# A change to a kernel

A Trainium2 kernel in Tile. Each change is traced through the code before it is run; then its result is given, and at the end why.

## The inputs

The reference program's inputs, by name, type and shape:

~~~text
x: float32 [8, 32, 256, 256]
L0_conv_conv_w: float32 [32, 32]
L0_conv_conv_b: float32 [32]
L1_conv_weight: float32 [32, 32, 3, 3]
L2_conv_weight: float32 [32, 32, 3, 3]
L2_conv_bias: float32 [32]
L3_conv_pn_g: float32 [32]
L3_conv_pn_b: float32 [32]
L3_conv_k1_ln_g: float32 [16]
L3_conv_k1_ln_b: float32 [16]
L3_conv_k1_ws: float32 [16, 128]
L3_conv_k1_wb: float32 [16, 16]
L3_conv_k1_bb: float32 [16]
L3_conv_k2_ln_g: float32 [16]
L3_conv_k2_ln_b: float32 [16]
L3_conv_k2_ws: float32 [16, 128]
L3_conv_k2_wb: float32 [16, 16]
L3_conv_k2_bb: float32 [16]
L3_conv_k3_ln_g: float32 [32]
L3_conv_k3_ln_b: float32 [32]
L3_conv_k3_ws: float32 [32, 256]
L3_conv_k3_wb: float32 [32, 32]
L3_conv_k3_bb: float32 [32]
L3_conv_k4_ln_g: float32 [32]
L3_conv_k4_ln_b: float32 [32]
L3_conv_k4_ws: float32 [32, 256]
L3_conv_k4_wb: float32 [32, 32]
L3_conv_k4_bb: float32 [32]
~~~

## The kernel

This version passes the check below.

~~~python
from contextlib import ExitStack
import numpy as np
import concourse.bass as bass
import concourse.tile as tile
from concourse import bass_isa, mybir
from concourse._compat import with_exitstack
F32 = mybir.dt.float32
BF16 = mybir.dt.bfloat16
I32 = mybir.dt.int32
AF = mybir.ActivationFunctionType
ALU = mybir.AluOpType
AX = mybir.AxisListType
PSUM = bass.MemoryType.PSUM
DRAM = bass.MemoryType.DRAM
P = 128
C = 32
NQ = 4
H = W = 256
HB = H // NQ
R = 8
NCH = HB // R
CH = R * W
NH = 2
U = CH // NH
WH = W // NH
GRID = 8
DENOM = 4.0 / 7.0
EPS = 1e-5
QMAX = 127.0
ROUND = 12582912.0
QSCALE = 2.0**-7
SQRT2 = float(np.float32(np.sqrt(2.0)))
LN_EXP_SET = 6
PE_TAPS = 12
ACT_SQUARES = 2
B0, B2, PNG, PNB = range(4)
KCOL = 4
C32, J32, C16, J16, MG, MS, IDENT, ONES = range(8)
NMAT = 8
NSEL = 2 * C - 1 + 3 * C
@with_exitstack
def kernel_body(
    ctx: ExitStack,
    tc: tile.TileContext,
    x: bass.AP,
    cols: bass.AP,
    mats: bass.AP,
    sel: bass.AP,
    w0: bass.AP,
    w1_in: bass.AP,
    w1_out: bass.AP,
    w2: bass.AP,
    wk: bass.AP,
    out: bass.AP,
):
    nc = tc.nc
    nb = x.shape[0]
    nc.scalar.add_instruction(
        mybir.InstLoadActFuncSet(
            name=nc.get_next_instruction_name(),
            engine=mybir.EngineType.Activation,
            act_func_set_id=LN_EXP_SET,
        )
    )
    const = ctx.enter_context(tc.tile_pool(name="const", bufs=1))
    xpool = ctx.enter_context(tc.tile_pool(name="xpool", bufs=1))
    small = ctx.enter_context(tc.tile_pool(name="small", bufs=2))
    scratch = ctx.enter_context(tc.tile_pool(name="scratch", bufs=2, space=DRAM))
    def load_x(b):
        tiles = []
        for k in range(NCH):
            xk = xpool.tile([P, R, W], F32, tag=f"x{k}", name=f"x{k}_{b}")
            for q in range(NQ):
                r0 = q * HB + k * R
                nc.sync.dma_start(xk[q * C : (q + 1) * C], x[b, :, r0 : r0 + R, :])
            tiles.append(xk)
        return tiles
    def store_x(b, k, xk):
        for q in range(NQ):
            r0 = q * HB + k * R
            nc.sync.dma_start(out[b, :, r0 : r0 + R, :], xk[q * C : (q + 1) * C])
    cols_sb = const.tile([P, cols.shape[1]], F32, name="cols_sb")
    nc.sync.dma_start(cols_sb, cols)
    mats_sb = const.tile([P, NMAT, P], F32, name="mats_sb")
    nc.sync.dma_start(mats_sb, mats)
    w0_sb = const.tile([P, P], F32, name="w0_sb")
    nc.sync.dma_start(w0_sb, w0)
    xs = load_x(0)
    w2_sb = const.tile([P, 9, P], F32, name="w2_sb")
    nc.sync.dma_start(w2_sb, w2)
    wk_sb = const.tile([P, 4, GRID + 1, P], F32, name="wk_sb")
    nc.sync.dma_start(wk_sb, wk)
    def col(i):
        return cols_sb[:, i : i + 1]
    def mat(i):
        return mats_sb[:, i, :]
    eps_c = const.tile([P, 1], F32, name="eps_c")
    nc.vector.memset(eps_c, EPS)
    one_c = const.tile([P, 1], F32, name="one_c")
    nc.vector.memset(one_c, 1.0)
    kg = const.tile([P, 4], F32, name="kg")
    kb = const.tile([P, 4, GRID], F32, name="kb")
    for n in range(4):
        nc.vector.tensor_scalar(kg[:, n : n + 1], col(KCOL + 3 * n), 1.0 / DENOM, None, ALU.mult)
        for k in range(GRID):
            grid_k = float(np.float32(-2.0 + 4.0 * k / (GRID - 1)))
            nc.vector.tensor_scalar(
                kb[:, n, k : k + 1], col(KCOL + 3 * n + 1), grid_k, 1.0 / DENOM, ALU.subtract, ALU.mult
            )
    sel_b = const.tile([P, NSEL], BF16, name="sel_b")
    ones_b = const.tile([P, P], BF16, name="ones_b")
    w1q = const.tile([P, C * 9], F32, name="w1q")
    bias1 = const.tile([P, 1], F32, name="bias1")
    with tc.tile_pool(name="prep", bufs=1) as prep:
        sel_f = prep.tile([P, NSEL], F32, name="sel_f")
        nc.sync.dma_start(sel_f, sel)
        nc.vector.tensor_copy(sel_b, sel_f)
        nc.vector.tensor_copy(ones_b, mat(ONES))
        wi = prep.tile([P, C * 9], F32, name="wi")
        nc.sync.dma_start(wi, w1_in)
        wo = prep.tile([P, C * 9], F32, name="wo")
        nc.sync.dma_start(wo, w1_out)
        neg = prep.tile([P, C * 9], F32, name="neg")
        nc.vector.tensor_scalar(neg, wi, -1.0, None, ALU.mult)
        nc.vector.tensor_tensor(neg, neg, wi, ALU.max)
        top = prep.tile([P, 1], F32, name="top")
        nc.vector.tensor_reduce(top, neg, AX.X, ALU.max)
        s = prep.tile([P, 1], F32, name="s")
        nc.gpsimd.partition_all_reduce(s, top, P, bass_isa.ReduceOp.max)
        nc.vector.tensor_scalar(s, s, 1.0 / QMAX, 1e-8, ALU.mult, ALU.max)
        pw = prep.tile([P, 1], F32, name="pw")
        nc.vector.tensor_scalar(
            pw.bitcast(I32), s.bitcast(I32), 0x7F800000, None, ALU.bitwise_and
        )
        ipw = prep.tile([P, 1], F32, name="ipw")
        nc.vector.reciprocal(ipw, pw)
        up = prep.tile([P, 1], F32, name="up")
        nc.vector.tensor_scalar(up, s, ipw, SQRT2, ALU.mult, ALU.is_ge)
        nc.vector.tensor_scalar(up, up, -0.5, 1.0, ALU.mult, ALU.add)
        inv = prep.tile([P, 1], F32, name="inv")
        nc.vector.tensor_tensor(inv, ipw, up, ALU.mult)
        def quantise(dst, src):
            nc.vector.tensor_scalar(src, src, inv, QMAX, ALU.mult, ALU.min)
            nc.vector.tensor_scalar(src, src, -QMAX, ROUND, ALU.max, ALU.add)
            nc.vector.tensor_scalar(dst, src, ROUND, None, ALU.subtract)
        quantise(w1q, wi)
        quantise(wo, wo)
        nc.vector.tensor_reduce(bias1, wo, AX.X, ALU.add)
        nc.vector.tensor_scalar(bias1, bias1, QSCALE, None, ALU.mult)
    def new_stats(name):
        return small.tile([P, NCH, CH // 512, 6], F32, tag="stats", name=name)
    def add_stats(stats, k, xk):
        flat = xk.rearrange("p a b -> p (a b)")
        for i in range(CH // 512):
            nc.vector.bn_stats(stats[:, k, i, :], flat[:, i * 512 : (i + 1) * 512])
    def group_norm(stats, ps, name, tag="pt"):
        mv = small.tile([P, 2], F32, tag="mv", name=f"mv_{name}")
        nc.vector.bn_aggr(mv, stats.rearrange("p k i s -> p (k i s)"))
        p1 = ps.tile([P, 2], F32, tag=tag, name=f"p1_{name}")
        nc.tensor.matmul(p1, mat(MG), mv, start=True, stop=True)
        g = small.tile([P, 2], F32, tag="g", name=f"g_{name}")
        nc.vector.tensor_copy(g, p1)
        d = small.tile([P, 2], F32, tag="d", name=f"d_{name}")
        nc.vector.tensor_tensor(d, mv, g, ALU.subtract)
        nc.vector.tensor_tensor(d, d, d, ALU.mult)
        p2 = ps.tile([P, 2], F32, tag=tag, name=f"p2_{name}")
        nc.tensor.matmul(p2, mat(MG), d, start=True, stop=True)
        v = small.tile([P, 1], F32, tag="v", name=f"v_{name}")
        nc.vector.scalar_tensor_tensor(v, p2[:, 0:1], EPS, g[:, 1:2], ALU.add, ALU.add)
        rs = small.tile([P, 1], F32, tag="rs", name=f"rs_{name}")
        nc.scalar.activation(rs, v, AF.Ln)
        nc.scalar.activation(rs, rs, AF.Exp, scale=-0.5)
        t = small.tile([P, 1], F32, tag="t", name=f"t_{name}")
        nc.vector.tensor_tensor(t, rs, rs, ALU.mult)
        nc.vector.tensor_tensor(t, t, v, ALU.mult)
        nc.vector.tensor_scalar(t, t, -0.5, 1.5, ALU.mult, ALU.add)
        nc.vector.tensor_tensor(rs, rs, t, ALU.mult)
        return g[:, 0:1], rs
    def clear_pads(pad, n):
        rows, width = pad.shape[1:]
        nc.gpsimd.memset(pad[:, :, 0:n], 0.0)
        nc.gpsimd.memset(pad[:, :, width - n : width], 0.0)
        nc.gpsimd.memset(pad[0:C, 0:n, :], 0.0)
        nc.gpsimd.memset(pad[P - C : P, rows - n : rows, :], 0.0)
    def fill_halos(pad, n):
        rows = pad.shape[1]
        nc.sync.dma_start(pad[C:P, 0:n, :], pad[0 : P - C, rows - 2 * n : rows - n, :])
        nc.sync.dma_start(pad[0 : P - C, rows - n : rows, :], pad[C:P, n : 2 * n, :])
    def layer0(b, xs, stats):
        K, n = 5, 2
        with (
            tc.tile_pool(name="l0", bufs=1) as big,
            tc.tile_pool(name="l0s", bufs=2) as tmp,
            tc.tile_pool(name="l0p", bufs=2, space=PSUM) as ps,
        ):
            feat = big.tile([P, HB + 2 * n, W + 2 * n], F32, name=f"feat_{b}")
            clear_pads(feat, n)
            mean, rs = group_norm(stats, ps, f"0_{b}")
            for k in range(NCH):
                xn = tmp.tile([P, CH], F32, name=f"xn0_{b}_{k}", tag="xn0")
                nc.vector.tensor_scalar(
                    xn, xs[k].rearrange("p a b -> p (a b)"), mean, rs, ALU.subtract, ALU.mult
                )
                pt = ps.tile([P, CH // 512, 512], F32, tag="pt", name=f"pf_{b}_{k}")
                for i in range(CH // 512):
                    nc.tensor.matmul(
                        pt[:, i, :], w0_sb, xn[:, i * 512 : (i + 1) * 512], start=True, stop=True
                    )
                nc.scalar.activation(
                    feat[:, n + k * R : n + (k + 1) * R, n : n + W],
                    pt.rearrange("p i (a b) -> p (i a) b", b=W),
                    AF.Identity,
                    bias=col(B0),
                )
            fill_halos(feat, n)
            bins = [(i * H // K, -(-(i + 1) * H // K)) for i in range(K)]
            rowsum = big.tile([P, K, HB], F32, name=f"rowsum_{b}")
            for j, (s, e) in enumerate(bins):
                nc.vector.tensor_reduce(
                    rowsum[:, j, :], feat[:, n : n + HB, n + s : n + e], AX.X, ALU.add
                )
            part = big.tile([P, K, K], F32, name=f"part_{b}")
            nc.vector.memset(part, 0.0)
            for q in range(NQ):
                for i, (s, e) in enumerate(bins):
                    lo, hi = max(s - q * HB, 0), min(e - q * HB, HB)
                    if lo < hi:
                        rows = slice(q * C, (q + 1) * C)
                        nc.vector.tensor_reduce(
                            part[rows, i, :], rowsum[rows, :, lo:hi], AX.X, ALU.add
                        )
            pf = ps.tile([P, K * K], F32, tag="pt", name=f"pfilt_{b}")
            nc.tensor.matmul(
                pf, mat(MS), part.rearrange("p i j -> p (i j)"), start=True, stop=True
            )
            filt = big.tile([P, K * K], F32, name=f"filt_{b}")
            nc.vector.tensor_copy(filt, pf)
            diag = big.tile([P, PE_TAPS, P], F32, name=f"diag_{b}")
            for t in range(PE_TAPS):
                nc.vector.tensor_scalar(
                    diag[:, t, :], mat(IDENT), filt[:, t : t + 1], None, ALU.mult
                )
            stats = new_stats(f"stats1_{b}")
            for k in range(NCH):
                pt = ps.tile([P, CH // 512, 512], F32, tag="pt", name=f"pd_{b}_{k}")
                for t in range(PE_TAPS):
                    for i in range(CH // 512):
                        r0 = k * R + 2 * i + t // K
                        nc.tensor.matmul(
                            pt[:, i, :],
                            diag[:, t, :],
                            feat[:, r0 : r0 + 2, t % K : t % K + W],
                            start=(t == 0),
                            stop=(t == PE_TAPS - 1),
                        )
                for t in range(PE_TAPS, K * K):
                    r0 = k * R + t // K
                    nc.vector.scalar_tensor_tensor(
                        xs[k],
                        feat[:, r0 : r0 + R, t % K : t % K + W],
                        filt[:, t : t + 1],
                        xs[k],
                        ALU.mult,
                        ALU.add,
                    )
                xf = xs[k].rearrange("p a b -> p (a b)")
                nc.vector.tensor_tensor(xf, pt.rearrange("p i c -> p (i c)"), xf, ALU.add)
                add_stats(stats, k, xs[k])
            return stats
    def layer1(b, xs, stats):
        with (
            tc.tile_pool(name="l1", bufs=1) as big,
            tc.tile_pool(name="l1s", bufs=2) as tmp,
            tc.tile_pool(name="l1d", bufs=6) as dp,
            tc.tile_pool(name="l1p", bufs=2, space=PSUM) as ps,
        ):
            qx = big.tile([P, HB + 2, W + 2], BF16, name=f"qx_{b}")
            clear_pads(qx, 1)
            mean, rs = group_norm(stats, ps, f"1_{b}")
            rq = small.tile([P, 1], F32, tag="rq", name=f"rq_{b}")
            nc.vector.tensor_scalar(rq, rs, 1.0 / QSCALE, None, ALU.mult)
            for k in range(NCH):
                t = tmp.tile([P, R, W], F32, tag="t1", name=f"t1_{b}_{k}")
                nc.vector.tensor_scalar(t, xs[k], mean, rq, ALU.subtract, ALU.mult)
                nc.vector.tensor_scalar(t, t, QMAX, -QMAX, ALU.min, ALU.max)
                nc.vector.tensor_scalar(
                    qx[:, 1 + k * R : 1 + (k + 1) * R, 1 : 1 + W], t, ROUND, ROUND, ALU.add, ALU.subtract
                )
            fill_halos(qx, 1)
            stats = new_stats(f"stats2_{b}")
            for k in range(NCH):
                pt = ps.tile([P, CH // 512, 512], F32, tag="pt", name=f"pa_{b}_{k}")
                for t in range(9):
                    for i in range(CH // 512):
                        r0 = k * R + 2 * i + t // 3
                        nc.tensor.matmul(
                            pt[:, i, :],
                            ones_b,
                            qx[:, r0 : r0 + 2, t % 3 : t % 3 + W],
                            start=(t == 0),
                            stop=False,
                        )
                for o in range(C):
                    for t in range(9):
                        d = dp.tile([P, R, W + 2], BF16, tag="d", name=f"d_{b}_{k}_{o}_{t}")
                        r0 = k * R + t // 3
                        nc.vector.tensor_scalar(
                            d, qx[:, r0 : r0 + R, :], w1q[:, o * 9 + t : o * 9 + t + 1], None, ALU.max
                        )
                        for i in range(CH // 512):
                            nc.tensor.matmul(
                                pt[:, i, :],
                                sel_b[:, C - 1 - o : C - 1 - o + P],
                                d[:, 2 * i : 2 * i + 2, t % 3 : t % 3 + W],
                                start=False,
                                stop=(o == C - 1 and t == 8),
                            )
                xf = xs[k].rearrange("p a b -> p (a b)")
                nc.vector.scalar_tensor_tensor(
                    xf, pt.rearrange("p i c -> p (i c)"), bias1, xf, ALU.add, ALU.add
                )
                add_stats(stats, k, xs[k])
            return stats
    def layer2(b, xs, stats):
        with (
            tc.tile_pool(name="l2", bufs=1) as big,
            tc.tile_pool(name="l2p", bufs=2, space=PSUM) as ps,
        ):
            xn = big.tile([P, HB + 2, W + 2], F32, name=f"xn2_{b}")
            clear_pads(xn, 1)
            mean, rs = group_norm(stats, ps, f"2_{b}")
            for k in range(NCH):
                nc.vector.tensor_scalar(
                    xn[:, 1 + k * R : 1 + (k + 1) * R, 1 : 1 + W], xs[k], mean, rs, ALU.subtract, ALU.mult
                )
            fill_halos(xn, 1)
            stats = new_stats(f"stats3_{b}")
            for k in range(NCH):
                pt = ps.tile([P, CH // 512, 512], F32, tag="pt", name=f"pc_{b}_{k}")
                for t in range(9):
                    for i in range(CH // 512):
                        r0 = k * R + 2 * i + t // 3
                        nc.tensor.matmul(
                            pt[:, i, :],
                            w2_sb[:, t, :],
                            xn[:, r0 : r0 + 2, t % 3 : t % 3 + W],
                            start=(t == 0),
                            stop=(t == 8),
                        )
                xf = xs[k].rearrange("p a b -> p (a b)")
                nc.vector.scalar_tensor_tensor(
                    xf, pt.rearrange("p i c -> p (i c)"), col(B2), xf, ALU.add, ALU.add
                )
                add_stats(stats, k, xs[k])
            return stats
    def layer3(b, xs, stats):
        with (
            tc.tile_pool(name="l3", bufs=2) as sb,
            tc.tile_pool(name="l3p", bufs=1, space=PSUM) as ps,
        ):
            mean, rs = group_norm(stats, ps, f"3_{b}", tag="cen")
            def spans(t):
                return [t[:, i * 512 : (i + 1) * 512] for i in range(U // 512)]
            def normalise(src, centre, average, name):
                cen = ps.tile([P, U], F32, tag="cen", name=f"cen_{name}")
                for o, i in zip(spans(cen), spans(src)):
                    nc.tensor.matmul(o, mat(centre), i, start=True, stop=True)
                sq = sb.tile([P, U], F32, tag="sq", name=f"sq_{name}")
                nc.scalar.activation(sq, cen, AF.Square)
                yield None
                var = ps.tile([P, U], F32, tag="var", name=f"var_{name}")
                for o, i in zip(spans(var), spans(sq)):
                    nc.tensor.matmul(o, mat(average), i, start=True, stop=True)
                nc.scalar.activation(sq, var, AF.Ln, bias=eps_c)
                nc.scalar.activation(sq, sq, AF.Exp, scale=-0.5)
                ln = sb.tile([P, U], F32, tag="ln", name=f"ln_{name}", bufs=3)
                nc.vector.tensor_tensor(ln, cen, sq, ALU.mult)
                yield ln
            class Kan:
                def __init__(self, n, name):
                    self.n, self.name = n, name
                    self.mats = (C16, J16) if n < 2 else (C32, J32)
                def begin(self, src):
                    self.src = src
                    self.steps = normalise(src, *self.mats, self.name)
                    next(self.steps)
                def end(self):
                    self.ln = next(self.steps)
                    self.si = si = sb.tile([P, U], F32, tag="si", name=f"si_{self.name}")
                    nc.scalar.activation(si, self.src, AF.Abs)
                    nc.scalar.activation(si, si, AF.Exp, scale=-1.0)
                    nc.scalar.activation(si, si, AF.Ln, bias=one_c)
                    nc.vector.scalar_tensor_tensor(si, self.src, 0.0, si, ALU.min, ALU.subtract)
                    nc.scalar.activation(si, si, AF.Exp)
                    nc.gpsimd.tensor_tensor(si, si, self.src, ALU.mult)
                def main(self, between):
                    n, name = self.n, self.name
                    acc = ps.tile([P, U], F32, tag="acc", name=f"acc_{name}", bufs=2)
                    for k in range(GRID):
                        t = sb.tile([P, U], F32, tag="t", name=f"t_{name}_{k}", bufs=3)
                        if k < ACT_SQUARES:
                            nc.scalar.activation(
                                t, self.ln, AF.Square, bias=kb[:, n, k : k + 1], scale=kg[:, n : n + 1]
                            )
                        else:
                            nc.vector.tensor_scalar(
                                t, self.ln, kg[:, n : n + 1], kb[:, n, k : k + 1], ALU.mult, ALU.add
                            )
                            nc.vector.tensor_tensor(t, t, t, ALU.mult)
                        bas = sb.tile([P, U], F32, tag="bas", name=f"bas_{name}_{k}", bufs=3)
                        nc.scalar.activation(bas, t, AF.Exp, scale=-1.0)
                        for o, i in zip(spans(acc), spans(bas)):
                            nc.tensor.matmul(o, wk_sb[:, n, k, :], i, start=(k == 0), stop=False)
                        for step in between.get(k, ()):
                            step()
                    for o, i in zip(spans(acc), spans(self.si)):
                        nc.tensor.matmul(o, wk_sb[:, n, GRID, :], i, start=False, stop=True)
                    return acc
            def kbias(n):
                return col(KCOL + 3 * n + 2)
            def turned(scr):
                return scr.rearrange("(f r) (i w) -> (r i) f w", f=8, i=8)
            class Unit:
                def __init__(self, u):
                    self.k, self.h = divmod(u, NH)
                    self.name = f"{b}_{u}"
                    self.xv = xs[self.k][:, :, self.h * WH : (self.h + 1) * WH]
                    self.kans = [Kan(n, f"k{n + 1}_{self.name}") for n in range(4)]
                    self.back = []
                def enter(self):
                    name = self.name
                    self.xn = sb.tile([P, R, WH], F32, tag="xn", name=f"xn_{name}", bufs=1)
                    nc.vector.tensor_scalar(self.xn, self.xv, mean, rs, ALU.subtract, ALU.mult)
                    flat = self.xn.rearrange("p a b -> p (a b)")
                    self.steps = normalise(flat, C32, J32, f"pn_{name}")
                    next(self.steps)
                    nc.gpsimd.tensor_tensor(self.xv, self.xv, self.xn, ALU.add)
                def turn(self):
                    name = self.name
                    ln = next(self.steps)
                    self.y = y = sb.tile([P, U], F32, tag="y", name=f"y_{name}", bufs=3)
                    nc.vector.tensor_scalar(y, ln, col(PNG), col(PNB), ALU.mult, ALU.add)
                    yp = sb.tile([P, U], F32, tag="yp", name=f"yp_{name}", bufs=1)
                    nc.gpsimd.tensor_copy(
                        yp.rearrange("p (j i v) -> p j i v", j=8, i=R),
                        y.rearrange("p (i v j) -> p j i v", i=R, j=8),
                    )
                    self.turned = []
                    for d, t in (("a", y), ("d", yp)):
                        scr = scratch.tile([P, U], F32, tag=f"in_{d}", name=f"scr_{d}_{name}")
                        nc.sync.dma_start(scr, t)
                        yt = sb.tile([P, 8, WH], F32, tag="yt", name=f"yt_{d}_{name}", bufs=3)
                        nc.sync.dma_start(yt, turned(scr))
                        self.turned.append(yt.rearrange("p f w -> p (f w)"))
                def begin(self, n):
                    if n == 3:
                        a, d = self.back
                        z = sb.tile([P, U], F32, tag="y", name=f"z_{self.name}", bufs=3)
                        nc.gpsimd.tensor_tensor(z, a, self.e, ALU.add)
                        zv = z.rearrange("p (i v j) -> p i v j", i=R, j=8)
                        dv = d.rearrange("p (j i v) -> p i v j", j=8, i=R)
                        nc.gpsimd.tensor_tensor(zv, zv, dv, ALU.add)
                    self.kans[n].begin(self.turned[n] if n < 2 else self.y if n == 2 else z)
                def main(self, n, between):
                    kan = self.kans[n]
                    acc = kan.main(between)
                    if n == 3:
                        nc.vector.scalar_tensor_tensor(
                            self.xv, acc.rearrange("p (a b) -> p a b", a=R), kbias(n), self.xv, ALU.add, ALU.add
                        )
                        if self.h == NH - 1:
                            store_x(b, self.k, xs[self.k])
                        return
                    o = sb.tile([P, U], F32, tag="e" if n == 2 else "o", name=f"o_{kan.name}")
                    nc.vector.tensor_scalar(o, acc, kbias(n), None, ALU.add)
                    if n == 2:
                        self.e = o
                        return
                    scr = scratch.tile([P, U], F32, tag=f"out_{n}", name=f"scro_{kan.name}")
                    nc.sync.dma_start(turned(scr), o.rearrange("p (f w) -> p f w", f=8))
                    nat = sb.tile([P, U], F32, tag="nat", name=f"nat_{kan.name}")
                    nc.sync.dma_start(nat, scr)
                    self.back.append(nat)
            units = [Unit(u) for u in range(NCH * NH)] + [None]
            def steps(u, n, *at):
                if u is None:
                    return {}
                return {at[0]: [lambda: u.begin(n)], at[1]: [u.kans[n].end]}
            u = units[0]
            u.enter()
            u.turn()
            u.begin(2)
            u.kans[2].end()
            u.main(2, steps(u, 0, 3, 5))
            for u, v in zip(units, units[1:]):
                first = steps(u, 1, 0, 2)
                if v is not None:
                    first |= {4: [v.enter], 6: [v.turn]}
                u.main(0, first)
                u.main(1, steps(v, 2, 2, 4))
                if v is not None:
                    v.main(2, steps(u, 3, 5, 7))
                else:
                    u.begin(3)
                    u.kans[3].end()
                u.main(3, steps(v, 0, 2, 4))
    for b in range(nb):
        if b:
            xs = load_x(b)
        stats = new_stats(f"stats0_{b}")
        for k in range(NCH):
            add_stats(stats, k, xs[k])
        stats = layer0(b, xs, stats)
        stats = layer1(b, xs, stats)
        stats = layer2(b, xs, stats)
        layer3(b, xs, stats)
def _blocks(w, n):
    k, m = w.shape[-2:]
    out = np.zeros(w.shape[:-2] + (n * k, n * m), w.dtype)
    for i in range(n):
        out[..., i * k : (i + 1) * k, i * m : (i + 1) * m] = w
    return out
def _layout(i):
    pre = "L3_conv_"
    rep = lambda v: np.tile(v, NQ)
    turn = lambda v: np.tile(v.reshape(8, 2).T.reshape(16), 8)
    cols = [rep(i["L0_conv_conv_b"]), rep(i["L2_conv_bias"]), rep(i[pre + "pn_g"]), rep(i[pre + "pn_b"])]
    wk = []
    for n in (1, 2, 3, 4):
        g, lb, ws, wb, bb = (i[f"{pre}k{n}_{s}"] for s in ("ln_g", "ln_b", "ws", "wb", "bb"))
        put = turn if n < 3 else rep
        cols += [put(g), put(lb), put(bb)]
        if n < 3:
            s = ws.reshape(8, 2, 8, 2, GRID).transpose(4, 3, 2, 1, 0).reshape(GRID, 16, 16)
            m = wb.reshape(8, 2, 8, 2).transpose(3, 2, 1, 0).reshape(1, 16, 16)
        else:
            s = ws.reshape(C, C, GRID).transpose(2, 1, 0)
            m = wb.T[None]
        wk.append(_blocks(np.concatenate([s, m]), P // s.shape[-1]))
    w1 = i["L1_conv_weight"].reshape(C, C, 9)
    return {
        "cols": np.stack(cols, 1),
        "w0": _blocks(i["L0_conv_conv_w"].T, NQ),
        "w1_in": np.tile(w1.transpose(1, 0, 2).reshape(C, C * 9), (NQ, 1)),
        "w1_out": np.tile(w1.reshape(C, C * 9), (NQ, 1)),
        "w2": _blocks(i["L2_conv_weight"].transpose(2, 3, 1, 0).reshape(9, C, C), NQ).transpose(1, 0, 2),
        "wk": np.stack(wk).transpose(2, 0, 1, 3),
    }
def _constants():
    p = np.arange(P)
    same = lambda v: (v[:, None] == v[None, :]).astype(np.float64)
    b32, b16 = same(p // C), same(p // 16)
    mats = [None] * NMAT
    mats[C32], mats[J32] = np.eye(P) - b32 / C, b32 / C
    mats[C16], mats[J16] = np.eye(P) - b16 / 16, b16 / 16
    mats[MG] = same(p % C // 2) / (2 * NQ)
    mats[MS] = same(p % C) / 52.0**2
    mats[IDENT] = np.eye(P)
    mats[ONES] = b32 * QSCALE
    sel = np.zeros((P, NSEL))
    sel[p, p // C * C + C - 1] = -2.0 * QSCALE
    return {"mats": np.stack(mats, 1).astype(np.float32), "sel": sel.astype(np.float32)}
_ARGS = ["x", "cols", "mats", "sel", "w0", "w1_in", "w1_out", "w2", "wk"]
def kernel(**inputs):
    import concourse.bacc as bacc
    from concourse.bass_utils import run_bass_kernel_spmd as run
    inputs = {k: np.asarray(v) for k, v in inputs.items()}
    given = {"x": inputs["x"], **_layout(inputs), **_constants()}
    nc = bacc.Bacc("TRN2", target_bir_lowering=False, num_devices=1)
    arrays, args = {}, []
    for name in _ARGS:
        a = np.ascontiguousarray(given[name])
        arrays[f"in_{name}_dram"] = a
        args.append(
            nc.dram_tensor(f"in_{name}_dram", a.shape, mybir.dt.from_np(a.dtype), kind="ExternalInput").ap()
        )
    args.append(nc.dram_tensor("out_0_dram", inputs["x"].shape, F32, kind="ExternalOutput").ap())
    with tile.TileContext(nc) as tc:
        kernel_body(tc, *args)
    r = run(nc, [arrays], core_ids=[0])
    return r.results[0]["out_0_dram"]
~~~

## The check

Each version is built for the chip and then run in the instruction-level simulator with its race detector on. The run must end, and the outputs must be finite and agree with the reference within bounds. A version can fail by a data race, a semaphore race, a deadlock, NaN or inf, wrong values, a read of memory that it has not written, or a refusal by the build. The simulator fills memory that was never written with NaN and refuses most reads of bytes that still belong to an earlier tile. Tile gives a tile its slot at its first write; tiles of one tag take their slots in the order in which the code first writes them, while other ready work may be reordered; a deadlock over slots is found when the kernel is built. The race detector takes semaphore waits and drains, with what follows from them, as order. Queue order serves between TensorE's matmuls and transposes, except in the row-tile case below; on another engine it does not order a compute instruction's write after an earlier compute instruction's read, whatever the distance. It also counts as data races, when nothing orders them, two engines on one PSUM bank and 32-partition quadrant, reads included; two matmuls from different row tiles of one tiling mode into one bank and quadrant; and two Pool instructions in which different Q7 cores both read or both write the same 16 partitions, the cores being counted from each operand's start partition. A wait on an engine's compute instruction covers its earlier compute instructions. Most reads of SBUF or PSUM bytes last written under another tensor's name are refused, padding included.

## Change 1, to the kernel above

~~~diff
--- before.py
+++ after.py
@@ -35,9 +35,17 @@
 ACT_SQUARES = 2
 B0, B2, PNG, PNB = range(4)
 KCOL = 4
-C32, J32, C16, J16, MG, MS, IDENT, ONES = range(8)
-NMAT = 8
-NSEL = 2 * C - 1 + 3 * C
+C32, J32, C16, J16, MG, MS, IDENT, MV, RL = range(9)
+NMAT = 12
+NHALF = 2
+RH = HB // NHALF
+NG = 4
+OG = C // NG
+NJ = 4
+RJ = RH // NJ
+ACT_EVERY = 4
+def on_act(o, t):
+    return (o * 9 + t) % ACT_EVERY == ACT_EVERY - 1
 @with_exitstack
 def kernel_body(
     ctx: ExitStack,
@@ -63,29 +71,27 @@
         )
     )
     const = ctx.enter_context(tc.tile_pool(name="const", bufs=1))
-    xpool = ctx.enter_context(tc.tile_pool(name="xpool", bufs=1))
     small = ctx.enter_context(tc.tile_pool(name="small", bufs=2))
     scratch = ctx.enter_context(tc.tile_pool(name="scratch", bufs=2, space=DRAM))
-    def load_x(b):
+    def load_x(xpool, src, b):
         tiles = []
         for k in range(NCH):
             xk = xpool.tile([P, R, W], F32, tag=f"x{k}", name=f"x{k}_{b}")
             for q in range(NQ):
                 r0 = q * HB + k * R
-                nc.sync.dma_start(xk[q * C : (q + 1) * C], x[b, :, r0 : r0 + R, :])
+                nc.sync.dma_start(xk[q * C : (q + 1) * C], src[:, r0 : r0 + R, :])
             tiles.append(xk)
         return tiles
-    def store_x(b, k, xk):
+    def store_x(dst, k, xk):
         for q in range(NQ):
             r0 = q * HB + k * R
-            nc.sync.dma_start(out[b, :, r0 : r0 + R, :], xk[q * C : (q + 1) * C])
+            nc.sync.dma_start(dst[:, r0 : r0 + R, :], xk[q * C : (q + 1) * C])
     cols_sb = const.tile([P, cols.shape[1]], F32, name="cols_sb")
     nc.sync.dma_start(cols_sb, cols)
     mats_sb = const.tile([P, NMAT, P], F32, name="mats_sb")
     nc.sync.dma_start(mats_sb, mats)
     w0_sb = const.tile([P, P], F32, name="w0_sb")
     nc.sync.dma_start(w0_sb, w0)
-    xs = load_x(0)
     w2_sb = const.tile([P, 9, P], F32, name="w2_sb")
     nc.sync.dma_start(w2_sb, w2)
     wk_sb = const.tile([P, 4, GRID + 1, P], F32, name="wk_sb")
@@ -107,19 +113,15 @@
             nc.vector.tensor_scalar(
                 kb[:, n, k : k + 1], col(KCOL + 3 * n + 1), grid_k, 1.0 / DENOM, ALU.subtract, ALU.mult
             )
-    sel_b = const.tile([P, NSEL], BF16, name="sel_b")
-    ones_b = const.tile([P, P], BF16, name="ones_b")
+    sel_b = const.tile([P, 2 * OG + 9, C], BF16, name="sel_b")
+    wsum = const.tile([P, NG], F32, name="wsum")
     w1q = const.tile([P, C * 9], F32, name="w1q")
-    bias1 = const.tile([P, 1], F32, name="bias1")
     with tc.tile_pool(name="prep", bufs=1) as prep:
-        sel_f = prep.tile([P, NSEL], F32, name="sel_f")
+        sel_f = prep.tile([P, (2 * OG + 9) * C], F32, name="sel_f")
         nc.sync.dma_start(sel_f, sel)
-        nc.vector.tensor_copy(sel_b, sel_f)
-        nc.vector.tensor_copy(ones_b, mat(ONES))
+        nc.vector.tensor_copy(sel_b.rearrange("p a b -> p (a b)"), sel_f)
         wi = prep.tile([P, C * 9], F32, name="wi")
         nc.sync.dma_start(wi, w1_in)
-        wo = prep.tile([P, C * 9], F32, name="wo")
-        nc.sync.dma_start(wo, w1_out)
         neg = prep.tile([P, C * 9], F32, name="neg")
         nc.vector.tensor_scalar(neg, wi, -1.0, None, ALU.mult)
         nc.vector.tensor_tensor(neg, neg, wi, ALU.max)
@@ -139,43 +141,70 @@
         nc.vector.tensor_scalar(up, up, -0.5, 1.0, ALU.mult, ALU.add)
         inv = prep.tile([P, 1], F32, name="inv")
         nc.vector.tensor_tensor(inv, ipw, up, ALU.mult)
-        def quantise(dst, src):
-            nc.vector.tensor_scalar(src, src, inv, QMAX, ALU.mult, ALU.min)
-            nc.vector.tensor_scalar(src, src, -QMAX, ROUND, ALU.max, ALU.add)
-            nc.vector.tensor_scalar(dst, src, ROUND, None, ALU.subtract)
-        quantise(w1q, wi)
-        quantise(wo, wo)
-        nc.vector.tensor_reduce(bias1, wo, AX.X, ALU.add)
-        nc.vector.tensor_scalar(bias1, bias1, QSCALE, None, ALU.mult)
+        nc.vector.tensor_scalar(wi, wi, inv, QMAX, ALU.mult, ALU.min)
+        nc.vector.tensor_scalar(wi, wi, -QMAX, ROUND, ALU.max, ALU.add)
+        nc.vector.tensor_scalar(w1q, wi, ROUND, None, ALU.subtract)
+        wv = w1q.rearrange("p (o t) -> p o t", t=9)
+        nc.vector.memset(wi, 0.0)
+        wiv = wi.rearrange("p (o t) -> p o t", t=9)
+        for o in range(OG):
+            for t in range(9):
+                if not on_act(o, t):
+                    nc.vector.tensor_copy(wiv[:, o::OG, t], wv[:, o::OG, t])
+        wo = prep.tile([P, C], F32, name="wo")
+        nc.vector.tensor_reduce(wo, wiv, AX.X, ALU.add)
+        one_k = prep.tile([P, 1], F32, name="one_k")
+        nc.vector.memset(one_k, QSCALE)
+        with tc.tile_pool(name="prepp", bufs=2, space=PSUM) as ps:
+            for g in range(NG):
+                spread = prep.tile([P, NJ * NQ, OG], F32, name=f"spread{g}")
+                for i in range(NJ * NQ):
+                    nc.vector.tensor_copy(spread[:, i, :], wo[:, g * OG : (g + 1) * OG])
+                pw1 = ps.tile([P, 1], F32, tag="pw1", name=f"pw1_{g}")
+                nc.tensor.matmul(
+                    pw1, spread[:C].rearrange("p i o -> p (i o)"), one_k[:C], start=True, stop=True
+                )
+                nc.vector.tensor_copy(wsum[:, g : g + 1], pw1)
     def new_stats(name):
         return small.tile([P, NCH, CH // 512, 6], F32, tag="stats", name=name)
     def add_stats(stats, k, xk):
         flat = xk.rearrange("p a b -> p (a b)")
         for i in range(CH // 512):
             nc.vector.bn_stats(stats[:, k, i, :], flat[:, i * 512 : (i + 1) * 512])
-    def group_norm(stats, ps, name, tag="pt"):
-        mv = small.tile([P, 2], F32, tag="mv", name=f"mv_{name}")
-        nc.vector.bn_aggr(mv, stats.rearrange("p k i s -> p (k i s)"))
-        p1 = ps.tile([P, 2], F32, tag=tag, name=f"p1_{name}")
-        nc.tensor.matmul(p1, mat(MG), mv, start=True, stop=True)
-        g = small.tile([P, 2], F32, tag="g", name=f"g_{name}")
+    def group_norm(stats, ps, name, tag="pt", average=MG):
+        n = stats.shape[1] if average == MV else 1
+        mv = small.tile([P, n, 2], F32, tag=f"mv{n}", name=f"mv_{name}")
+        for i in range(n):
+            part = stats[:, i] if average == MV else stats
+            nc.vector.bn_aggr(mv[:, i, :], part.rearrange("p k i s -> p (k i s)"))
+        p1 = ps.tile([P, n, 2], F32, tag=tag, name=f"p1_{name}")
+        nc.tensor.matmul(p1, mat(average), mv, start=True, stop=True)
+        g = small.tile([P, n, 2], F32, tag=f"g{n}", name=f"g_{name}")
         nc.vector.tensor_copy(g, p1)
-        d = small.tile([P, 2], F32, tag="d", name=f"d_{name}")
+        d = small.tile([P, n, 2], F32, tag=f"d{n}", name=f"d_{name}")
         nc.vector.tensor_tensor(d, mv, g, ALU.subtract)
         nc.vector.tensor_tensor(d, d, d, ALU.mult)
-        p2 = ps.tile([P, 2], F32, tag=tag, name=f"p2_{name}")
-        nc.tensor.matmul(p2, mat(MG), d, start=True, stop=True)
-        v = small.tile([P, 1], F32, tag="v", name=f"v_{name}")
-        nc.vector.scalar_tensor_tensor(v, p2[:, 0:1], EPS, g[:, 1:2], ALU.add, ALU.add)
-        rs = small.tile([P, 1], F32, tag="rs", name=f"rs_{name}")
+        p2 = ps.tile([P, n, 2], F32, tag=tag, name=f"p2_{name}")
+        nc.tensor.matmul(p2, mat(average), d, start=True, stop=True)
+        v = small.tile([P, n], F32, tag=f"v{n}", name=f"v_{name}")
+        nc.vector.scalar_tensor_tensor(v, p2[:, :, 0], EPS, g[:, :, 1], ALU.add, ALU.add)
+        rs = small.tile([P, n], F32, tag=f"rs{n}", name=f"rs_{name}")
         nc.scalar.activation(rs, v, AF.Ln)
         nc.scalar.activation(rs, rs, AF.Exp, scale=-0.5)
-        t = small.tile([P, 1], F32, tag="t", name=f"t_{name}")
+        t = small.tile([P, n], F32, tag=f"t{n}", name=f"t_{name}")
         nc.vector.tensor_tensor(t, rs, rs, ALU.mult)
         nc.vector.tensor_tensor(t, t, v, ALU.mult)
         nc.vector.tensor_scalar(t, t, -0.5, 1.5, ALU.mult, ALU.add)
+        if average == MV:
+            nc.vector.tensor_tensor(g[:, :, 1], rs, t, ALU.mult)
+            p3 = ps.tile([P, 2], F32, tag=tag, name=f"p3_{name}")
+            for i in range(n):
+                nc.tensor.matmul(p3, mat(RL + i), g[:, i, :], start=(i == 0), stop=(i == n - 1))
+            m = small.tile([P, 2], F32, tag="m", name=f"m_{name}")
+            nc.vector.tensor_copy(m, p3)
+            return m[:, 0:1], m[:, 1:2]
         nc.vector.tensor_tensor(rs, rs, t, ALU.mult)
-        return g[:, 0:1], rs
+        return g[:, 0, 0:1], rs
     def clear_pads(pad, n):
         rows, width = pad.shape[1:]
         nc.gpsimd.memset(pad[:, :, 0:n], 0.0)
@@ -186,7 +215,7 @@
         rows = pad.shape[1]
         nc.sync.dma_start(pad[C:P, 0:n, :], pad[0 : P - C, rows - 2 * n : rows - n, :])
         nc.sync.dma_start(pad[0 : P - C, rows - n : rows, :], pad[C:P, n : 2 * n, :])
-    def layer0(b, xs, stats):
+    def layer0(b, xs, x1, stats):
         K, n = 5, 2
         with (
             tc.tile_pool(name="l0", bufs=1) as big,
@@ -266,60 +295,82 @@
                 xf = xs[k].rearrange("p a b -> p (a b)")
                 nc.vector.tensor_tensor(xf, pt.rearrange("p i c -> p (i c)"), xf, ALU.add)
                 add_stats(stats, k, xs[k])
+                store_x(x1, k, xs[k])
             return stats
-    def layer1(b, xs, stats):
-        with (
-            tc.tile_pool(name="l1", bufs=1) as big,
-            tc.tile_pool(name="l1s", bufs=2) as tmp,
-            tc.tile_pool(name="l1d", bufs=6) as dp,
-            tc.tile_pool(name="l1p", bufs=2, space=PSUM) as ps,
-        ):
-            qx = big.tile([P, HB + 2, W + 2], BF16, name=f"qx_{b}")
+    def quantise(b, x1, qx, stats):
+        with tc.tile_pool(name="l1q", bufs=4) as tmp, tc.tile_pool(name="l1qp", bufs=2, space=PSUM) as ps:
             clear_pads(qx, 1)
             mean, rs = group_norm(stats, ps, f"1_{b}")
             rq = small.tile([P, 1], F32, tag="rq", name=f"rq_{b}")
             nc.vector.tensor_scalar(rq, rs, 1.0 / QSCALE, None, ALU.mult)
             for k in range(NCH):
                 t = tmp.tile([P, R, W], F32, tag="t1", name=f"t1_{b}_{k}")
-                nc.vector.tensor_scalar(t, xs[k], mean, rq, ALU.subtract, ALU.mult)
+                for q in range(NQ):
+                    r0 = q * HB + k * R
+                    nc.sync.dma_start(t[q * C : (q + 1) * C], x1[:, r0 : r0 + R, :])
+                nc.vector.tensor_scalar(t, t, mean, rq, ALU.subtract, ALU.mult)
                 nc.vector.tensor_scalar(t, t, QMAX, -QMAX, ALU.min, ALU.max)
                 nc.vector.tensor_scalar(
                     qx[:, 1 + k * R : 1 + (k + 1) * R, 1 : 1 + W], t, ROUND, ROUND, ALU.add, ALU.subtract
                 )
             fill_halos(qx, 1)
-            stats = new_stats(f"stats2_{b}")
-            for k in range(NCH):
-                pt = ps.tile([P, CH // 512, 512], F32, tag="pt", name=f"pa_{b}_{k}")
-                for t in range(9):
-                    for i in range(CH // 512):
-                        r0 = k * R + 2 * i + t // 3
+    def layer1(b, qx, x1, x2):
+        def by_groups(d):
+            return d.rearrange("(g o) (q h j r) w -> g h j q o (r w)", g=NG, q=NQ, h=NHALF, j=NJ)
+        with (
+            tc.tile_pool(name="l1s", bufs=2) as tmp,
+            tc.tile_pool(name="l1d", bufs=6) as dp,
+            tc.tile_pool(name="l1p", bufs=2, space=PSUM) as ps,
+        ):
+            stats = small.tile([P, NG, NHALF, NJ, 6], F32, tag="stats1", name=f"stats2_{b}", bufs=1)
+            for h in range(NHALF):
+                for g in range(NG):
+                    name = f"{b}_{h}_{g}"
+                    xr = tmp.tile([P, RJ * W], F32, tag="xr", name=f"xr_{name}")
+                    for j in range(NJ):
+                        nc.sync.dma_start(xr[j * C : (j + 1) * C], by_groups(x1)[g, h, j])
+                    pt = ps.tile([P, NJ, 512], F32, tag="pt", name=f"pa_{name}")
+                    def distance(o, t):
+                        d = dp.tile([P, RH, W + 2], BF16, tag="d", name=f"d_{name}_{o}_{t}")
+                        src = qx[:, h * RH + t // 3 : (h + 1) * RH + t // 3, :]
+                        at = (g * OG + o) * 9 + t
+                        if on_act(o, t):
+                            nc.scalar.activation(d, src, AF.Abs, bias=w1q[:, at : at + 1], scale=-1.0)
+                        else:
+                            nc.vector.tensor_scalar(d, src, w1q[:, at : at + 1], None, ALU.max)
+                        return d
+                    def add(n, t, rows, start):
+                        for i in range(NJ):
+                            for j in range(NJ):
+                                r0 = j * RJ + 2 * i
+                                nc.tensor.matmul(
+                                    pt[j * C : (j + 1) * C, i, :],
+                                    sel_b[:, n, :],
+                                    rows[:, r0 : r0 + 2, t % 3 : t % 3 + W],
+                                    start=start,
+                                    stop=False,
+                                )
+                    for t in range(9):
+                        add(2 * OG + t, t, qx[:, h * RH + t // 3 : (h + 1) * RH + t // 3, :], t == 0)
+                    terms = [(o, t) for o in range(OG) for t in range(9)]
+                    for i in range(0, len(terms), ACT_EVERY):
+                        some = terms[i : i + ACT_EVERY]
+                        last = distance(*some[-1])
+                        for term in some[:-1]:
+                            add(term[0], term[1], distance(*term), False)
+                        add(OG + some[-1][0], some[-1][1], last, False)
+                    for i in range(NJ):
                         nc.tensor.matmul(
-                            pt[:, i, :],
-                            ones_b,
-                            qx[:, r0 : r0 + 2, t % 3 : t % 3 + W],
-                            start=(t == 0),
-                            stop=False,
+                            pt[:, i, :], mat(IDENT), xr[:, i * 512 : (i + 1) * 512], start=False, stop=True
                         )
-                for o in range(C):
-                    for t in range(9):
-                        d = dp.tile([P, R, W + 2], BF16, tag="d", name=f"d_{b}_{k}_{o}_{t}")
-                        r0 = k * R + t // 3
-                        nc.vector.tensor_scalar(
-                            d, qx[:, r0 : r0 + R, :], w1q[:, o * 9 + t : o * 9 + t + 1], None, ALU.max
-                        )
-                        for i in range(CH // 512):
-                            nc.tensor.matmul(
-                                pt[:, i, :],
-                                sel_b[:, C - 1 - o : C - 1 - o + P],
-                                d[:, 2 * i : 2 * i + 2, t % 3 : t % 3 + W],
-                                start=False,
-                                stop=(o == C - 1 and t == 8),
-                            )
-                xf = xs[k].rearrange("p a b -> p (a b)")
-                nc.vector.scalar_tensor_tensor(
-                    xf, pt.rearrange("p i c -> p (i c)"), bias1, xf, ALU.add, ALU.add
-                )
-                add_stats(stats, k, xs[k])
+                    xo = tmp.tile([P, RJ * W], F32, tag="xo", name=f"xo_{name}")
+                    nc.scalar.activation(
+                        xo, pt.rearrange("p i c -> p (i c)"), AF.Identity, bias=wsum[:, g : g + 1]
+                    )
+                    for i in range(NJ):
+                        nc.vector.bn_stats(stats[:, g, h, i, :], xo[:, i * 512 : (i + 1) * 512])
+                    for j in range(NJ):
+                        nc.sync.dma_start(by_groups(x2)[g, h, j], xo[j * C : (j + 1) * C])
             return stats
     def layer2(b, xs, stats):
         with (
@@ -328,7 +379,7 @@
         ):
             xn = big.tile([P, HB + 2, W + 2], F32, name=f"xn2_{b}")
             clear_pads(xn, 1)
-            mean, rs = group_norm(stats, ps, f"2_{b}")
+            mean, rs = group_norm(stats, ps, f"2_{b}", average=MV)
             for k in range(NCH):
                 nc.vector.tensor_scalar(
                     xn[:, 1 + k * R : 1 + (k + 1) * R, 1 : 1 + W], xs[k], mean, rs, ALU.subtract, ALU.mult
@@ -469,7 +520,7 @@
                             self.xv, acc.rearrange("p (a b) -> p a b", a=R), kbias(n), self.xv, ALU.add, ALU.add
                         )
                         if self.h == NH - 1:
-                            store_x(b, self.k, xs[self.k])
+                            store_x(out[b], self.k, xs[self.k])
                         return
                     o = sb.tile([P, U], F32, tag="e" if n == 2 else "o", name=f"o_{kan.name}")
                     nc.vector.tensor_scalar(o, acc, kbias(n), None, ALU.add)
@@ -505,15 +556,22 @@
                     u.kans[3].end()
                 u.main(3, steps(v, 0, 2, 4))
     for b in range(nb):
-        if b:
-            xs = load_x(b)
-        stats = new_stats(f"stats0_{b}")
-        for k in range(NCH):
-            add_stats(stats, k, xs[k])
-        stats = layer0(b, xs, stats)
-        stats = layer1(b, xs, stats)
-        stats = layer2(b, xs, stats)
-        layer3(b, xs, stats)
+        x1 = scratch.tile([C, H, W], F32, tag="x1", name=f"x1_{b}")
+        x2 = scratch.tile([C, H, W], F32, tag="x2", name=f"x2_{b}")
+        with tc.tile_pool(name="xa", bufs=1) as xpool:
+            xs = load_x(xpool, x[b], b)
+            stats = new_stats(f"stats0_{b}")
+            for k in range(NCH):
+                add_stats(stats, k, xs[k])
+            stats = layer0(b, xs, x1, stats)
+        with tc.tile_pool(name="qx", bufs=1) as qpool:
+            qx = qpool.tile([P, HB + 2, W + 2], BF16, name=f"qx_{b}")
+            quantise(b, x1, qx, stats)
+            stats = layer1(b, qx, x1, x2)
+        with tc.tile_pool(name="xb", bufs=1) as xpool:
+            xs = load_x(xpool, x2, f"2_{b}")
+            stats = layer2(b, xs, stats)
+            layer3(b, xs, stats)
 def _blocks(w, n):
     k, m = w.shape[-2:]
     out = np.zeros(w.shape[:-2] + (n * k, n * m), w.dtype)
@@ -556,10 +614,22 @@
     mats[MG] = same(p % C // 2) / (2 * NQ)
     mats[MS] = same(p % C) / 52.0**2
     mats[IDENT] = np.eye(P)
-    mats[ONES] = b32 * QSCALE
-    sel = np.zeros((P, NSEL))
-    sel[p, p // C * C + C - 1] = -2.0 * QSCALE
-    return {"mats": np.stack(mats, 1).astype(np.float32), "sel": sel.astype(np.float32)}
+    mats[MV] = same(p % OG // 2) / (2 * P // OG)
+    for g in range(NG):
+        m = np.zeros((P, P))
+        for q in range(NQ):
+            for o in range(OG):
+                m[q * OG + o, q * C + g * OG + o] = 1.0
+        mats[RL + g] = m
+    sel = np.zeros((P, 2 * OG + 9, C))
+    for o in range(OG):
+        at = p // C * OG + o
+        sel[p, o, at] = -2 * QSCALE
+        sel[p, OG + o, at] = -QSCALE
+        for t in range(9):
+            if not on_act(o, t):
+                sel[p, 2 * OG + t, at] = QSCALE
+    return {"mats": np.stack(mats, 1).astype(np.float32), "sel": sel.reshape(P, -1).astype(np.float32)}
 _ARGS = ["x", "cols", "mats", "sel", "w0", "w1_in", "w1_out", "w2", "wk"]
 def kernel(**inputs):
     import concourse.bacc as bacc
~~~

### Trace

1. The hunks, in order.
 - Constants: MV=7, RL=8, NMAT=12, NHALF=2, RH=32, NG=4, OG=8, NJ=4, RJ=8. `on_act` is true when (9o+t)%4 is 3.
 - `xpool` moves out of the outer level. `load_x` takes the pool and the DRAM side as arguments, `store_x` the DRAM side.
 - Prep: `sel_b` becomes [128,25,32] bf16. `wsum` [128,4] replaces `bias1`, through `spread{g}`, `one_k` and PSUM tag `pw1`.
 - `group_norm` gains an MV form with n=4, tags mv4, g4, d4, v4, rs4, t4, m, and a third matmul.
 - `layer0` stores `xs` into DRAM `x1`.
 - `quantise` reads `x1` and fills `qx`.
 - `layer1` is rewritten over (h, g), with column-tiled matmuls, ACT distances and output to DRAM `x2`.
 - `layer2` uses MV. The driver opens pools `xa`, `qx`, `xb` in turn. Host `mats` and `sel` change.

2. Indices of `mats`. `range(9)` gives RL=8 and `mats[RL + g]` fills 8 to 11. C32 to IDENT fill 0 to 6, and MV fills 7. No entry stays None. `mats_sb` has 12 planes. `sel` reshapes to 128 × 800, equal to `sel_f`.

3. Is the algebra of the distance right? For a DVE term the contribution is -2Q·max(x,w) + Q·x + Q·w = -Q|x-w|. `sel[p, o, at] = -2 * QSCALE` supplies the first part. `sel[p, 2*OG+t, at] = QSCALE`, only when not `on_act`, supplies the second. `wsum` supplies the third. For an ACT term, Abs(-x+w) is multiplied by -Q through plane OG+o.
 Terms are cut in fours: indices 0..3, middle 36..39, last 68..71. The fourth index is always 3 mod 4, which is `on_act`, and the other three never are. The two partitions of the work agree.
 In bf16, |x-w| is at most 254, an integer below 256, so it is exact, and so is the max.

4. `wsum`. `wi` is cleared after `w1q` is produced from it, and `wiv[:, o::OG, t]` takes channels o, o+8, o+16, o+24, matching local o in every group. `wo[p, c]` is the sum over taps for input channel p. `spread[:C]` is [32, 16, 8], so output partition m holds channel g·8 + m%8, summed over 32 input channels times Q. Partitions of `pt` are j·32+q·8+o, so m%8=o. Right. All 16 `spread` rows are written before the matmul; `one_k` is set by memset.

5. The matmuls of `add`. The stationary operand is [128,32], the moving one [128,2,256], the output `pt[j*C:(j+1)*C, i, :]` is 32 partitions by 512 fp32, one bank. `at = p // C * OG + o` ranges 0..31. Rows: r0=j·8+2i, first 0, middle 18 (j=2,i=1), last 30, so r0+2 reaches 32 within RH. The `qx` slice ends at 64+2=66, the tile's height.
 Does a start flag clear a neighbour's partial sum? For t=0 there are 16 matmuls with `start=True`, one per (bank i, quadrant j). The Trainium skill's PSUM page states that the clear covers the bank times the quadrants written. Each clears only its own quadrant, and no accumulation has begun in that one. The identity matmul with `start=False` then meets bits set in all four quadrants and adds. `stop` has no effect on the hardware.

6. Row tiles. All of these contract over 128 partitions from partition 0, so the row tile is the same; only column tiles differ. The output starts at 0, 32, 64 and 96 are legal. Queue order serves. `spread[:C]` contracts over 32 rows, but its bank is reused only after the DVE copy has read it, so no two row tiles share a bank unordered.

7. PSUM space. `pt` is 4 banks times bufs=2, all 8 banks. `l0p`, `l1qp` and `prepp` are closed by then. `l1p` holds only tag `pt`. It fits. `xo` is read out of `pt` by one ACT instruction; DVE reads `xo`, so no second engine reads that bank.

8. Residual path. `by_groups(x1)[g, h, j]` has shape [q=4, o=8, 2048], with row q·64+h·32+j·8+r. The SBUF side `xr[j*C:(j+1)*C]` is [32, 2048], partition q·8+o. Element order agrees: first q=0,o=0; last q=3,o=7 at partition j·32+31. Does a DMA accept [4,8,2048] against [32,2048]? q has stride 16384 and o stride 65536, so they cannot merge in DRAM. Counts are equal at 65536, and the SBUF side steps partitions in dim 0 only, as the Trainium skill's DMA page demands. Whether the builder wants equal shapes is not shown by any printed line, so a residual risk remains. `mat(IDENT)` adds `xr` in the layout of `pt`; row content i·512 is rows 2i, 2i+1 of the j block, the same as `pt[:, i]`.

9. Who writes `x1` and `x2` before they are read? `store_x(x1, k, xs[k])` for k=0..7 and q=0..3 covers all 256 rows. `x2` is written for h 0..1, g 0..3, j 0..3, all q and o: 32 channels by 256 rows. Both are Tile tiles, so reads wait on the writes.

10. Slots. `d` has 6 slots, and at most four distances are alive per group: `last` is written first and consumed after three others. ACT may run ahead, but first writes follow code order and the tiles of each earlier group are used by matmuls that need no `d` of a later group. No cycle. `xr` and `xo` have two slots each.

11. `group_norm` in MV form. stats is [128,4,2,4,6]; `stats[:, i]` is [128,2,4,6], which fits "p k i s". Each partition of a slot covers 8·512=4096 elements. `same(p % OG // 2)` joins 2 channels × 16 partitions = 32, divided by 2·128/8=32. `v` takes one PSUM input and one SBUF input. `g[:, :, 1]` is rewritten after `v` read it, and Tile orders that. RL has a 1 at (q·8+o, q·32+g·8+o), so output channel g·8+o takes slot g; four matmuls accumulate into one bank, start at 0 and stop at 3. The other calls have n=1 and return `g[:, 0, 0:1]`.

12. Space in SBUF. Layer 3 is tightest: `xb` 65536; 27 slots of 4096 make 110592. const with 32-byte rounding: 64+6144+512+4608+18432+32+32+32+128+1600+32+1152 = 32768. small: 1536+768+384+448+64 = 3200. Total 212096 against about 208 KiB (about 212,800), leaving about 700 bytes. Layer 1: 6·16512=99072, `qx` 34056, `l1s` 32768, plus 35968, gives 201864. Layer 0: 65536+70720+16384+1280+6144, near 160300 plus 35968. All fit, layer 3 narrowly.

13. Legality. `nc.scalar.activation(d, src, AF.Abs, bias=...)` uses a [128,1] fp32 SBUF bias; Abs is already used under the loaded set. The in-place `t` of `quantise` is elementwise at identical addresses. The unused `w1_out` remains only an input.

14. Weighing. No race, hole in the writes or wrong index was found. The riskiest new access is the identity accumulation over quadrants begun separately, closed by `start` being set for every (i, j) at t=0. The residual doubts are the unequal DMA shapes and the about 700 bytes left in layer 3. The forecast is that the version passes.

Verdict before the run: it passes the check (chance of passing: 80 in 100).

### Result

The version passed the check. It also gave the right result on a Trainium2 chip.

## Why change 1 passed

A near version was refused by the build:

~~~text
ValueError: Not enough space for pool "l1d" with 64.5 kb per partition, max_allocated=0 in MemoryType.SB. There was 26.65625 kb per partition left
  Pool allocated at kernel.py:286
  line 613, in kernel: kernel_body(tc, *args)
~~~

From that version to this one (the hunks that bear on the fault; 6 others are left out):

~~~diff
--- before.py
+++ after.py
@@ -70,8 +72,7 @@
     )
     const = ctx.enter_context(tc.tile_pool(name="const", bufs=1))
-    xpool = ctx.enter_context(tc.tile_pool(name="xpool", bufs=1))
     small = ctx.enter_context(tc.tile_pool(name="small", bufs=2))
     scratch = ctx.enter_context(tc.tile_pool(name="scratch", bufs=2, space=DRAM))
-    def load_x(src, b):
+    def load_x(xpool, src, b):
         tiles = []
         for k in range(NCH):
@@ -92,5 +93,4 @@
     w0_sb = const.tile([P, P], F32, name="w0_sb")
     nc.sync.dma_start(w0_sb, w0)
-    xs = load_x(x[0], 0)
     w2_sb = const.tile([P, 9, P], F32, name="w2_sb")
     nc.sync.dma_start(w2_sb, w2)
@@ -278,14 +298,6 @@
                 store_x(x1, k, xs[k])
             return stats
-    def layer1(b, xs, x1, x2, stats):
-        def by_groups(d):
-            return d.rearrange("(g o) (q h j r) w -> g h j q o (r w)", g=NG, q=NQ, h=NHALF, j=NJ)
-        with (
-            tc.tile_pool(name="l1", bufs=1) as big,
-            tc.tile_pool(name="l1s", bufs=2) as tmp,
-            tc.tile_pool(name="l1d", bufs=4) as dp,
-            tc.tile_pool(name="l1p", bufs=2, space=PSUM) as ps,
-        ):
-            qx = big.tile([P, HB + 2, W + 2], BF16, name=f"qx_{b}")
+    def quantise(b, x1, qx, stats):
+        with tc.tile_pool(name="l1q", bufs=4) as tmp, tc.tile_pool(name="l1qp", bufs=2, space=PSUM) as ps:
             clear_pads(qx, 1)
             mean, rs = group_norm(stats, ps, f"1_{b}")
@@ -294,5 +306,8 @@
             for k in range(NCH):
                 t = tmp.tile([P, R, W], F32, tag="t1", name=f"t1_{b}_{k}")
-                nc.vector.tensor_scalar(t, xs[k], mean, rq, ALU.subtract, ALU.mult)
+                for q in range(NQ):
+                    r0 = q * HB + k * R
+                    nc.sync.dma_start(t[q * C : (q + 1) * C], x1[:, r0 : r0 + R, :])
+                nc.vector.tensor_scalar(t, t, mean, rq, ALU.subtract, ALU.mult)
                 nc.vector.tensor_scalar(t, t, QMAX, -QMAX, ALU.min, ALU.max)
                 nc.vector.tensor_scalar(
@@ -300,27 +315,30 @@
                 )
             fill_halos(qx, 1)
-            stats = small.tile([P, NG, NHALF, NJ, 6], F32, tag="stats1", name=f"stats2_{b}")
+    def layer1(b, qx, x1, x2):
+        def by_groups(d):
+            return d.rearrange("(g o) (q h j r) w -> g h j q o (r w)", g=NG, q=NQ, h=NHALF, j=NJ)
+        with (
+            tc.tile_pool(name="l1s", bufs=2) as tmp,
+            tc.tile_pool(name="l1d", bufs=6) as dp,
+            tc.tile_pool(name="l1p", bufs=2, space=PSUM) as ps,
+        ):
+            stats = small.tile([P, NG, NHALF, NJ, 6], F32, tag="stats1", name=f"stats2_{b}", bufs=1)
             for h in range(NHALF):
                 for g in range(NG):
                     name = f"{b}_{h}_{g}"
                     xr = tmp.tile([P, RJ * W], F32, tag="xr", name=f"xr_{name}")
-                    nc.sync.dma_start(xr.rearrange("(j q o) f -> j q o f", j=NJ, q=NQ), by_groups(x1)[g, h])
+                    for j in range(NJ):
+                        nc.sync.dma_start(xr[j * C : (j + 1) * C], by_groups(x1)[g, h, j])
                     pt = ps.tile([P, NJ, 512], F32, tag="pt", name=f"pa_{name}")
-                    for i in range(NJ):
-                        nc.tensor.matmul(
-                            pt[:, i, :], mat(IDENT), xr[:, i * 512 : (i + 1) * 512], start=True, stop=False
-                        )
                     def distance(o, t):
                         d = dp.tile([P, RH, W + 2], BF16, tag="d", name=f"d_{name}_{o}_{t}")
                         src = qx[:, h * RH + t // 3 : (h + 1) * RH + t // 3, :]
                         at = (g * OG + o) * 9 + t
-                        if (o * 9 + t) % ACT_EVERY == ACT_EVERY - 1:
-                            nc.scalar.activation(d, src, AF.Abs, bias=w1n[:, at : at + 1])
+                        if on_act(o, t):
+                            nc.scalar.activation(d, src, AF.Abs, bias=w1q[:, at : at + 1], scale=-1.0)
                         else:
-                            nc.vector.tensor_scalar(
-                                d, src, w1q[:, at : at + 1], 0.0, ALU.subtract, ALU.abs_max
-                            )
+                            nc.vector.tensor_scalar(d, src, w1q[:, at : at + 1], None, ALU.max)
                         return d
-                    def add(o, t, d):
+                    def add(n, t, rows, start):
                         for i in range(NJ):
                             for j in range(NJ):
@@ -530,16 +557,20 @@
                 u.main(3, steps(v, 0, 2, 4))
     for b in range(nb):
-        if b:
-            xs = load_x(x[b], b)
-        stats = new_stats(f"stats0_{b}")
-        for k in range(NCH):
-            add_stats(stats, k, xs[k])
         x1 = scratch.tile([C, H, W], F32, tag="x1", name=f"x1_{b}")
         x2 = scratch.tile([C, H, W], F32, tag="x2", name=f"x2_{b}")
-        stats = layer0(b, xs, x1, stats)
-        stats = layer1(b, xs, x1, x2, stats)
-        xs = load_x(x2, f"2_{b}")
-        stats = layer2(b, xs, stats)
-        layer3(b, xs, stats)
+        with tc.tile_pool(name="xa", bufs=1) as xpool:
+            xs = load_x(xpool, x[b], b)
+            stats = new_stats(f"stats0_{b}")
+            for k in range(NCH):
+                add_stats(stats, k, xs[k])
+            stats = layer0(b, xs, x1, stats)
+        with tc.tile_pool(name="qx", bufs=1) as qpool:
+            qx = qpool.tile([P, HB + 2, W + 2], BF16, name=f"qx_{b}")
+            quantise(b, x1, qx, stats)
+            stats = layer1(b, qx, x1, x2)
+        with tc.tile_pool(name="xb", bufs=1) as xpool:
+            xs = load_x(xpool, x2, f"2_{b}")
+            stats = layer2(b, xs, stats)
+            layer3(b, xs, stats)
 def _blocks(w, n):
     k, m = w.shape[-2:]
~~~

Layer 1 could most easily have broken on SBUF space. One distance tile, `dp.tile([P, RH, W + 2], BF16, tag="d", ...)`, takes 32·258·2 = 16512 bytes per partition.

The near version asked for `bufs=4`, which is 66048 bytes, the message's 64.5 kb. By then the pool `xpool`, open for the whole kernel, held eight 8192-byte tiles (65536 bytes), and `l1s` held `t1`, `xr` and `xo` twice each (49152). Only 26.65625 kb remained.

This version asks for more, `bufs=6` or 99072 bytes, and still fits. `with tc.tile_pool(name="xa", bufs=1) as xpool:` closes before the pool `qx` opens, and `xb` opens only after layer 1. The `t1` tiles live in `l1q`, closed when `quantise` returns. Layer 1 then holds 99072 + 34080 + 32768 + 32768 + 3200 = 201888 bytes, against about 208 KiB (212992). With the 65536 bytes still held it would be 267424 (not run).

Closing `xa` is sound because `store_x(x1, k, xs[k])` saves every chunk. `quantise` and `xr` read `x1` back, and `load_x(xpool, x2, f"2_{b}")` refills from `x2`, which the (h, g, j) loops cover.

The rule comes from the message: pools open together must fit in a partition. The size is from the Trainium skill's SBUF page.

The trace in hindsight. Step 12 decided the space question and step 9 the round trip through DRAM.

One number in step 12 is unrounded: "`qx` 34056" is 66·258·2, but with the 32-byte rounding used there for const it takes 34080, so layer 1 is 201888, not "201864". The layer 3 sum recounts to 212096, leaving about 700 of about 212,800.

Step 14 named the identity accumulation as riskiest. The near version's refusal was over space instead, although step 5's reason, `start` for every (i, j) at t=0, holds.

The pass settles step 8's open doubt: the [4,8,2048] DRAM view against a [32,2048] SBUF slice is accepted. It also settles that layer 3 fits. The chip run gave the right result as well.

To carry over. When a change adds large rotating buffers to one phase, add up per partition every pool open at that moment, outer pools included. Where an outer pool is closed to make room, check that its data is stored in full before it closes and reloaded before the next use.
